# A change to a kernel

A Trainium2 kernel in Tile for eight cores. Each change is traced through the code before it is run; then its result is given, and at the end why.

## The inputs

From the reference program:

~~~python
kernel_name = 'mk_conv_preact_d2_conv_nchw256_f8a961'
~~~

The reference program's inputs, by name, type and shape, before any split over the cores:

~~~text
x: bfloat16 [4, 256, 64, 64]
L0_conv_Wq: bfloat16 [256, 256]
L0_conv_Wk: bfloat16 [256, 256, 2, 2]
L0_conv_Wv: bfloat16 [256, 256, 2, 2]
L0_conv_rel_h: bfloat16 [1, 8, 32, 1, 32]
L0_conv_rel_w: bfloat16 [1, 8, 32, 32, 1]
L1_conv_w_qkv: bfloat16 [768, 256]
L1_conv_b_qkv: bfloat16 [768]
L1_conv_w_pe: bfloat16 [256, 1, 7, 7]
L1_conv_b_pe: bfloat16 [256]
L1_conv_w_proj: bfloat16 [256, 256]
L1_conv_b_proj: bfloat16 [256]
~~~

## The kernel

This version passes the check below. Parts that the changes do not touch are left out, as marked.

~~~python
from collections import deque
import concourse.masks as masks
from concourse import bass, mybir
BF = mybir.dt.bfloat16
F32 = mybir.dt.float32
I32 = mybir.dt.int32
ACT = mybir.ActivationFunctionType
ALU = mybir.AluOpType
AX = mybir.AxisListType
RG = [list(range(8))]
SCALE = 32 ** -0.5
GN_EPS = 1e-5
VW = 34
PADW = 70
SWITCH = 0.109
EVAC = 1.0
STEP = 1.118
VROWS = 23
def input_shard_spec():
    return {
        "x": ("core_a", None, ("core_b", "hbm"), None),
        "L0_conv_rel_w": (None, None, None, ("core_b", "hbm"), None),
    }
class Unit:
    def __init__(self, layer, b):
        self.layer, self.b = layer, b
        self.K = self.q = self.V = None
class Kernel:
    def __init__(self, tc, ins, outs, sb, pp):
        self.tc, self.nc, self.ins, self.outs = tc, tc.nc, ins, outs
        self.sb, self.pp = sb, pp
        self.out_time = 0.0
        self.chains = []
        self.seq = 0
        self.free = {"bg": 0.0, "cv": 0.0}
        self.conv_open = False
        self.cols = 0.0
        self.now = 0.0
        self.mode = "full"
    def t(self, shape, dtype, name, bufs=1, tag=None):
        return self.sb.tile(shape, dtype, name=name, tag=tag or name, bufs=bufs)
    def bank_names(self):
        return ["bg"] if self.conv_open else ["bg", "cv"]
    def bg(self, shape=(128, 512), dtype=F32):
        self.last = min(self.bank_names(), key=lambda n: self.free[n])
        self.free[self.last] = self.now + 1e3
        return self.bgp.tile(list(shape), dtype, name=self.last, tag=self.last)
    def mm(self, out, lhsT, rhs, start, stop, rows=128):
        n = 1
        for d in rhs.shape[1:]:
            n *= d
        self.cols += n * rows / 128
        self.nc.tensor.matmul(out, lhsT=lhsT, rhs=rhs, start=start, stop=stop)
    def tr(self, out, src):
        self.cols += 128
        self.nc.tensor.transpose(out, src, self.ident[:])
    def setup(self):
        nc, ins = self.nc, self.ins
# ... lines 59 to 61 left out
        def slot(v, lo, hi):
            return nc.s_assert_within(v, lo, hi, skip_runtime_bounds_check_because=why)
# ... lines 64 to 71 left out
        self.xs = [self.t([128, 2, 1024], BF, f"xs{b}") for b in range(2)]
# ... lines 73 to 107 left out
        self.WqT = self.t([128, 2, 256], BF, "WqT")
        self.WpT = self.t([128, 2, 256], BF, "WpT")
        self.WqkvT = self.t([128, 2, 3, 256], BF, "WqkvT")
        sv = self.gn_stats(self.xs[0])
        ev = self.gn_gather(sv)
        for cc in range(2):
            for o in range(2):
                if cc + o == 0:
                    ps = self.hp.tile([128, 512], BF, name="h", tag="h")
# ... lines 117 to 121 left out
    def conv_w(self, dst, src, copies):
        for i in range(4):
            cc, t0 = i // 2, i % 2 * 2
            ps = self.hp.tile([128, 512], BF, name="h", tag="h")
            for tap in (t0, t0 + 1):
                for o in range(2):
                    c0 = (tap - t0) * 256 + o * 128
                    self.tr(ps[:, c0 : c0 + 128], src[:, o, :].rearrange("p (c t) -> p c t", t=4)[:, cc * 128 : cc * 128 + 128, tap])
            copies[i](dst[cc][:, t0 : t0 + 2, :].rearrange("p t o -> p (t o)"), ps[:])
    def setup_late(self, gate):
        nc, ins = self.nc, self.ins
# ... lines 133 to 136 left out
        self.xload(1, 1)
        nc.sync.dma_start(out=wqkv, in_=ins["L1_conv_w_qkv"].rearrange("(o p) c -> p o c", p=128))
        nc.sync.dma_start(out=wp, in_=ins["L1_conv_w_proj"].rearrange("(o p) c -> p o c", p=128))
        self.bqkv16 = self.t([128, 3, 2], BF, "bqkv16")
        self.bmisc16 = self.t([128, 2, 2], BF, "bmisc16")
        self.wst = self.t([128, 8, 2, 7], BF, "wst")
        nc.gpsimd.memset(self.wst[:], 0.0)
    def load_small(self):
        nc, ins = self.nc, self.ins
        for h in range(8):
            nc.sync.dma_start(
                out=self.bqkv16[32 * (h % 4) : 32 * (h % 4) + 32, :, h // 4],
                in_=ins["L1_conv_b_qkv"][96 * h : 96 * h + 96].rearrange("(t d) -> d t", t=3),
            )
        nc.sync.dma_start(out=self.bmisc16[:, 0, :], in_=ins["L1_conv_b_pe"].rearrange("(o p) -> p o", p=128))
        nc.sync.dma_start(out=self.bmisc16[:, 1, :], in_=ins["L1_conv_b_proj"].rearrange("(o p) -> p o", p=128))
        wpe = ins["L1_conv_w_pe"].rearrange("(j c) z y x -> c (j z) y x", c=32)
        for s in range(4):
            for g in range(2):
                if 4 * g + s < 7:
                    nc.sync.dma_start(out=self.wst[s : s + 125 : 4, :, g, :], in_=wpe[:, :, 4 * g + s, :])
    def xload(self, b, c):
        self.nc.sync.dma_start(
            out=self.xs[b][:, c, :],
            in_=self.ins["x"][b, c * 128 : (c + 1) * 128].rearrange("p h w -> p (h w)"),
        )
    def setup_l1(self):
        nc = self.nc
        wqkv, wp = self.raw
        def qkvw(cc):
            def f():
                bank = self.bg((128, 1024), BF)
                for o in range(6):
                    self.tr(bank[:, o * 128 : o * 128 + 128], wqkv[:, o, cc * 128 : cc * 128 + 128])
                nc.vector.tensor_copy(
                    self.WqkvT[:, cc].rearrange("p t (h d) -> p t h d", d=32),
                    bank[:, 0:768].rearrange("p (h t d) -> p t h d", t=3, d=32),
                )
            return f
        def projw():
            bank = self.bg((128, 1024), BF)
            for cc in range(2):
                for o in range(2):
                    self.tr(bank[:, cc * 256 + o * 128 : cc * 256 + o * 128 + 128], wp[:, o, cc * 128 : cc * 128 + 128])
            nc.vector.tensor_copy(self.WpT[:].rearrange("p c o -> p (c o)"), bank[:, 0:512])
        def biases():
            self.bqkv = self.t([128, 3, 2], F32, "bqkv")
            nc.vector.tensor_copy(self.bqkv[:], self.bqkv16[:])
            self.bmisc = self.t([128, 2, 2], F32, "bmisc")
            nc.vector.tensor_copy(self.bmisc[:], self.bmisc16[:])
            self.bcat = self.t([128, 2], F32, "bcat")
            nc.vector.tensor_add(self.bcat[:], self.bqkv[:, 2, :], self.bmisc[:, 0, :])
            self.m32 = self.t([128, 32], BF, "m32")
            with nc.allow_low_precision(reason="sum of one 1 and three 0"):
                nc.vector.tensor_reduce(self.m32[:], self.ident[:].rearrange("p (c s) -> p c s", s=4), axis=AX.X, op=ALU.add)
            self.Wc = self.t([128, 2, 14, 4, 32], BF, "Wc")
        def wc(o, j):
            return lambda: nc.gpsimd.tensor_tensor(
                self.Wc[:, o, :, j, :],
                self.m32[:].unsqueeze(1).to_broadcast([128, 14, 32]),
                self.wst[:, o * 4 + j].rearrange("p g x -> p (g x)").unsqueeze(2).to_broadcast([128, 14, 32]),
                op=ALU.mult,
            )
        items = [(0.01, None, self.load_small), (0.4, "both", qkvw(0)), (0.4, "both", qkvw(1)), (0.27, "both", projw), (0.01, None, biases)]
# ... lines 201 to 203 left out
        self.chain(3, items, 13.0)
    def allgather(self, dst, src):
        with self.tc.collective(replica_groups=RG, shared_outs=[dst], sems=1) as cc:
            (recv,) = cc.sems
            cc.remote_dma_broadcast_einops(dst, src, remote_sem=recv, repeat="R p f -> S p R f")
            cc.wait_inc(recv, 16, acquire=[dst])
    def gn_stats(self, src, st=None):
        nc = self.nc
        sv = self.t([128, 2, 2], F32, "gsv", 2)
        m2 = self.t([128, 2], F32, "gm2", 2)
        given = st is not None
        if not given:
            st = self.t([128, 2, 2, 6], F32, "gst", 2)
        for c in range(2):
            if not given:
                for h in range(2):
                    nc.vector.bn_stats(out=st[:, c, h, :], in_=src[:, c, h * 512 : (h + 1) * 512])
        for c in range(2):
            nc.vector.bn_aggr(out=sv[:, c, :], in_=st[:, c])
        nc.vector.tensor_mul(m2[:], sv[:, :, 0], sv[:, :, 0])
        nc.vector.tensor_add(sv[:, :, 1], sv[:, :, 1], m2[:])
        return sv
    def gn_gather(self, sv):
        ev = self.t([128, 8, 4], F32, "gev", 2)
        self.allgather(ev[:], sv[:].rearrange("p c s -> p (c s)"))
        return ev
    def gn_sum(self, ev):
        red = self.t([128, 4], F32, "gred", 2)
        self.nc.vector.tensor_reduce(
            red[:], ev[:, bass.ds(self.quad0, 4), :].rearrange("p r f -> p f r"), axis=AX.X, op=ALU.add
        )
        return red
    def gn_scale(self, red, act=False):
        nc = self.nc
        ps = self.hp.tile([128, 512], F32, name="h", tag="h") if act else self.bg()
# ... lines 239 to 271 left out
    def gn_apply(self, src, scale, nb):
        xn = self.t([128, 2, 1024], BF, "xn")
        for c in range(2):
            self.nc.vector.tensor_scalar(xn[:, c, :], src[:, c, :], scale[:, c : c + 1], nb[:, c : c + 1], ALU.mult, ALU.add)
        return xn
    def gn_apply_taps(self, src, scale, nb, act=False):
        nc = self.nc
        xt = [self.t([128, 4, 256], BF, f"xt{c}", 2) for c in range(2)]
# ... lines 280 to 287 left out
        return xt
    def l0_k(self, xt, u, o, ps, part=None):
        for cc in (0, 1) if part is None else (part,):
            for tap in range(4):
                self.mm(
                    ps, self.WkT[cc][:, tap, o * 128 : o * 128 + 128], xt[cc][:, tap, :], (cc, tap) == (0, 0), (cc, tap) == (1, 3)
                )
        if part != 0:
            self.nc.vector.tensor_tensor(u.kq[o][:], ps, self.pos[o][:].rearrange("p i j -> p (i j)"), op=ALU.add)
    def l0_send(self, u, what, o):
        src = (u.kq, u.vq)[what][o]
        ev = self.t([128, 8, 256], BF, "lev", 4)
        u.ev[what, o] = ev
        self.allgather(ev[:], src[:] if what == 0 else src[:].rearrange("p k f -> p (k f)"))
    def l0_take(self, u, what, o):
        ev = u.ev[what, o]
        for p in range(1, 4):
            src = ev[:, bass.ds(self.turn_slot[p], 1), :]
            if what == 0:
                self.nc.vector.tensor_copy(u.K[o][:, p * 256 : p * 256 + 256], src.rearrange("p s k -> p (s k)"))
            else:
                self.nc.vector.tensor_copy(
                    u.V[o][:, 2 * p : 2 * p + 2, :, 0:32], src.rearrange("p s (k h d) -> p (s k) h d", k=2, h=4)
                )
    def l0_v(self, xt, u, o, ps, part=None):
        for k in (0, 1) if part is None else (part,):
            n = 0
# ... lines 315 to 324 left out
    def new_v(self, u):
        u.V = [self.t([128, 8, 4, VW], BF, f"V{o}", 2) for o in range(2)]
        for o in range(2):
            self.nc.gpsimd.memset(u.V[o][:, :, :, 32:VW], 1.0)
    def l0_q(self, xt, u, o, a, ps, act=False):
        for cc in range(2):
            self.mm(
                ps,
                self.WqT[:, cc, o * 128 : o * 128 + 128],
                xt[cc][:, 2 * a : 2 * a + 2, :].rearrange("p b k -> p (b k)"),
                cc == 0,
                cc == 1,
            )
        dst = u.q[o][:].rearrange("p (i a j b) -> p a b i j", i=8, a=2, j=32, b=2)[:, a]
        src = ps.rearrange("p (b i j) -> p b i j", b=2, i=8)
        if act:
            self.nc.scalar.copy(dst, src)
        else:
            self.nc.vector.tensor_copy(dst, src)
    def new_qk(self, u):
        u.q = [self.t([128, 1024], BF, f"q{o}", 2) for o in range(2)]
        u.K = [self.t([128, 1024], BF, f"K{o}", 2) for o in range(2)]
    def new_l0(self, u):
        u.kq = [self.t([128, 256], BF, f"kq{o}", 2) for o in range(2)]
        u.vq = [self.t([128, 2, 128], BF, f"vq{o}", 2) for o in range(2)]
        u.ev = {}
        u.ready = 0
        self.new_qk(u)
        self.new_v(u)
    def l0_items(self, u, box, o):
        bank = {}
        def k(part):
            def f():
                if part == 0:
                    bank["k"] = self.bg()[:, 0:256]
                self.l0_k(box["xt"], u, o, bank["k"], part)
                if part:
                    self.l0_send(u, 0, o)
            return f
        def v(part):
            def f():
                if part == 0:
                    bank["v"] = self.bg((128, 2, 128))[:]
                self.l0_v(box["xt"], u, o, bank["v"], part)
                if part:
                    self.l0_send(u, 1, o)
            return f
        def q(a):
            return lambda: self.l0_q(box["xt"], u, o, a, self.bg()[:])
        def take():
            self.l0_take(u, 0, o)
            self.l0_take(u, 1, o)
            u.ready += 1
        work = [(0.53, "open", k(0)), (0.53, "close", k(1)), (0.53, "open", v(0)), (0.53, "close", v(1))]
        return work + [(0.53, "both", q(0)), (0.53, "both", q(1)), 5.5, (0.01, None, take)]
    def proj_rows(self, out, WT, col0, xn, half, bias):
        ps = self.bg()[:]
        for cc in range(2):
            self.mm(ps, WT(cc)[:, col0 : col0 + 128], xn[:, cc, half * 512 : half * 512 + 512], cc == 0, cc == 1)
        src = ps if len(out.shape) == 2 else ps.rearrange("p (r w) -> p r w", w=out.shape[-1])
        self.nc.vector.tensor_scalar(out, src, bias, None, ALU.add)
    def chain(self, prio, items, delay=0.0):
        self.chains.append([prio, self.seq, self.now + delay, deque(items)])
        self.seq += 1
    def cost(self, item, mode):
        return item[0] + (SWITCH if item[0] > 0.02 and mode != self.mode else 0.0)
    def allowed(self, item):
        kind = item[1]
        if kind in ("open", "both") and min(self.free[n] for n in self.bank_names()) > self.now:
            return False
        if kind == "conv" and not self.conv_open and self.free["cv"] > self.now:
            return False
        return len(item) < 4 or item[3]()
    def run_bg(self, deadline, conv):
        while True:
            pick = None
            for ch in sorted(self.chains, key=lambda c: (c[0], c[1])):
                while ch[3] and isinstance(ch[3][0], float) and ch[2] <= self.now:
                    ch[2] = self.now + ch[3].popleft()
                if not ch[3] or ch[2] > self.now or (ch[3][0][1] == "conv") != conv and ch[3][0][0] > 0.02:
                    continue
                if self.allowed(ch[3][0]):
                    pick = ch
                    break
            self.chains = [c for c in self.chains if c[3]]
            if pick is None:
                return
            item = pick[3][0]
            mode = "col" if conv else "full"
            c = self.cost(item, mode)
            if self.now + c > deadline:
                return
            pick[3].popleft()
            end = self.now + c
            item[2]()
            self.now = end
            if item[0] > 0.02:
                self.mode = mode
            if item[1] in ("close", "both"):
                self.free[pick[4] if len(pick) > 4 else self.last] = end + EVAC
            if item[1] == "open":
                if len(pick) > 4:
                    pick[4] = self.last
                else:
                    pick.append(self.last)
            if conv and not self.conv_open:
                self.free["cv"] = end + EVAC
    def drain_bg(self, pred):
        while pred() and self.chains:
            self.now += 0.5
            self.run_bg(1e9, False)
            self.run_bg(1e9, True)
    def prep_l0(self, u):
        box = {}
        def stats():
            box["ev"] = self.gn_gather(self.gn_stats(self.xs[u.b]))
        def total():
            box["red"] = self.gn_sum(box["ev"])
        def scales():
            box["sc"] = self.gn_scale(box["red"])
        def norm():
            box["xt"] = self.gn_apply_taps(self.xs[u.b], *box["sc"])
            self.new_l0(u)
        self.chain(1, [(0.01, None, stats), 5.5, (0.01, None, total), 2.0, (0.06, "both", scales), 6.0, (0.01, None, norm), 3.0] + self.l0_items(u, box, 0) + self.l0_items(u, box, 1), 10.0)
    def prep_l1(self, u, x1, st):
        nc = self.nc
        u.x1 = x1
        u.done = 0
        box = {}
        u.cat = self.t([128, 2, 1024], BF, "cat", 2)
        u.have = {}
        u.ready = 0
        u.conv_left = 4
        u.halo_time = 1e9
        def stats():
            box["ev"] = self.gn_gather(self.gn_stats(x1, st))
        def total():
            box["red"] = self.gn_sum(box["ev"])
        def scales():
            box["sc"] = self.gn_scale(box["red"])
        def norm():
            box["xn"] = self.gn_apply(x1, *box["sc"])
            self.new_qk(u)
            self.new_v(u)
            u.vp = self.t([128, 2, VROWS * PADW], BF, "vpad", 2)
            nc.gpsimd.memset(u.vp[:], 0.0)
        def vt(o, half):
            def f():
                dst = u.vp[:, o, :].rearrange("p (r w) -> p r w", w=PADW)[:, 3 + 8 * half : 11 + 8 * half, 3:67]
                self.proj_rows(dst, lambda cc: self.WqkvT[:, cc, 2], o * 128, box["xn"], half, self.bqkv[:, 2, o : o + 1])
            return f
        def qk(t, o, half):
            def f():
                self.proj_rows(
                    (u.q, u.K)[t][o][:, half * 512 : half * 512 + 512],
                    lambda cc: self.WqkvT[:, cc, t],
                    o * 128,
                    box["xn"],
                    half,
                    self.bqkv[:, t, o : o + 1],
                )
                u.ready += 1
            return f
        def v(pair):
            def f():
                ps = self.bg((128, 2, 256))
                for k in range(2):
                    n0 = (2 * pair + k) * 128
                    for cc in range(2):
                        self.mm(ps[:, k, :], box["xn"][:, cc, n0 : n0 + 128], self.WqkvT[:, cc, 2], cc == 0, cc == 1)
                for o in range(2):
                    nc.vector.tensor_copy(
                        u.V[o][:, 2 * pair : 2 * pair + 2, :, 0:32],
                        ps[:, :, o * 128 : o * 128 + 128].rearrange("p k (h d) -> p k h d", d=32),
                    )
                u.ready += 1
            return f
        vr = lambda o: u.vp[:, o, :].rearrange("p (r w) -> p r w", w=PADW)
        def halo_send():
            send = self.t([128, 2, 2, 192], BF, "hsend")
            for o in range(2):
                nc.vector.tensor_copy(send[:, 0, o, :].rearrange("p (r w) -> p r w", w=64), vr(o)[:, 3:6, 3:67])
                nc.vector.tensor_copy(send[:, 1, o, :].rearrange("p (r w) -> p r w", w=64), vr(o)[:, 16:19, 3:67])
            box["hev"] = ev = self.t([128, 10, 768], BF, "hev")
            nc.gpsimd.memset(ev[:, 0, :], 0.0)
            nc.gpsimd.memset(ev[:, 9, :], 0.0)
            self.allgather(ev[:, 1:9, :], send[:].rearrange("p e o f -> p (e o f)"))
            u.halo_time = self.now + 8.0
# ... lines 513 to 521 left out
        def stack(o):
            def f():
                if o == 0:
                    u.S = self.t([128, 2, 4, 20 * PADW], BF, "big")
                for j in range(4):
                    nc.sync.dma_start(out=u.S[:, o, j, :], in_=self.windows(u.vp[32 * j : 32 * j + 32, o, :]))
            return f
        def conv(o, half):
            bank = {}
            def part(k0, k1):
                def f():
                    if k0 == 0:
                        self.conv_open = True
                        bank["t"] = self.bgp.tile([128, 512], F32, name="cv", tag="cv")
                    ps = bank["t"]
                    for k in range(k0, k1):
                        g, dx = divmod(k, 7)
                        for j in range(4):
                            src = u.S[:, o, j, :].rearrange("p (r w) -> p r w", w=PADW)
                            self.mm(
                                ps[32 * j : 32 * j + 32, :].rearrange("p (r w) -> p r w", w=64),
                                self.Wc[:, o, k, j, :],
                                src[:, 8 * half + 4 * g : 8 * half + 4 * g + 8, dx : dx + 64],
                                k == 0,
                                k == 13,
                            )
                    if k1 == 14:
                        self.conv_open = False
                        u.conv_left -= 1
                        for qb in (2 * half, 2 * half + 1):
                            self.add_cat(u, o, qb, ps[:, (qb % 2) * 256 : (qb % 2) * 256 + 256], self.bcat[:, o : o + 1])
                return f
            return [(0.263, "conv", part(k, k + 1)) for k in range(14)]
        items = [(0.01, None, stats), 4.5, (0.01, None, total), 2.0, (0.06, "both", scales), 5.5, (0.01, None, norm), 2.0]
        for o in range(2):
            for half in range(2):
                items.append((0.53, "both", vt(o, half)))
        items += [2.0, (0.01, None, halo_send)]
        for t, o, half in ((1, 0, 0), (0, 0, 0), (1, 0, 1), (0, 0, 1), (1, 1, 0), (1, 1, 1), (0, 1, 0), (0, 1, 1)):
            items.append((0.53, "both", qk(t, o, half)))
        for pair in range(4):
            items.append((0.53, "both", v(pair)))
        self.chain(1, items, 1.0)
        prev = u.prev
        items = [(0.01, None, halo_take, lambda: self.now >= u.halo_time), 1.0]
        items += [(0.01, None, stack(0), lambda: prev is None or prev.conv_left == 0), (0.01, None, stack(1)), 9.5]
        items += [i for half in range(2) for o in range(2) for i in conv(o, half)]
        self.chain(4, items, 1.0)
    def windows(self, src):
        ap = [list(d) for d in src.ap]
        return bass.AP(tensor=src.tensor, offset=src.offset, ap=[ap[0], [PADW, 4], [1, 20 * PADW]])
    def add_cat(self, u, o, qb, src, bias):
        nc = self.nc
        dst = u.cat[:, o, qb * 256 : qb * 256 + 256]
        if (o, qb) not in u.have:
            u.have[o, qb] = 1
            if bias is None:
                nc.vector.tensor_copy(dst, src)
            else:
                nc.vector.tensor_scalar(dst, src, bias, None, ALU.add)
            return
        u.have[o, qb] = 2
        if bias is None:
            nc.vector.tensor_add(dst, src, dst)
        else:
            nc.vector.scalar_tensor_tensor(dst, src, bias, dst, op0=ALU.add, op1=ALU.add)
        if all(u.have.get((c, qb)) == 2 for c in range(2)):
            box = {}
            self.chain(
                2,
                [(0.53, "both", lambda: self.out_piece(u, qb, box), lambda: self.now >= self.out_time), 6.5, (0.01, None, lambda: self.store(u, qb, box))],
                0.7,
            )
    def out_piece(self, u, qb, box):
        nc = self.nc
        self.out_time = self.now + 7.5
        ps = self.bg((128, 2, 256))
        ob = self.t([128, 2, 256], BF, "ob", 3)
        for oo in range(2):
            for cc in range(2):
                self.mm(
                    ps[:, oo, :], self.WpT[:, cc, oo * 128 : oo * 128 + 128], u.cat[:, cc, qb * 256 : qb * 256 + 256],
                    cc == 0, cc == 1,
                )
        for oo in range(2):
            nc.vector.scalar_tensor_tensor(
                ob[:, oo, :], ps[:, oo, :], self.bmisc[:, 1, oo : oo + 1], u.x1[:, oo, qb * 256 : qb * 256 + 256],
                op0=ALU.add, op1=ALU.add,
            )
        box["og"] = self.t([128, 8, 512], BF, "og", 2)
        self.allgather(box["og"][:], ob[:].rearrange("p o n -> p (o n)"))
    def store(self, u, qb, box):
        og = box["og"]
        for g in range(2):
            for oo in range(2):
                dst = self.outs[0][2 * g + u.b, oo * 128 : oo * 128 + 128].rearrange("p (i r) w -> p i r w", i=4)
                self.nc.sync.dma_start(
                    out=dst[:, :, 4 * qb : 4 * qb + 4, :].rearrange("p i r w -> p i (r w)"),
                    in_=og[:, 4 * g : 4 * g + 4, oo * 256 : oo * 256 + 256],
                )
    def job_done(self, u, qb, o, acc):
        nc = self.nc
        a4 = acc[:, 0 : 8 * 33].rearrange("p (n f) -> p n f", f=33)
        rec = self.t([128, 8], F32, "rec", 4)
        at = self.t([128, 2, 128], BF, "at", 4)
        nc.vector.reciprocal(rec[:].unsqueeze(2), a4[:, :, 32:33])
        nc.vector.tensor_tensor(
            at[:].rearrange("p q (h d) -> p (q h) d", d=32),
            a4[:, :, 0:32],
            rec[:].unsqueeze(2).to_broadcast([128, 8, 32]),
            op=ALU.mult,
        )
        def turn():
            ps = self.bg((128, 1024), BF)
            for qc in range(2):
                self.tr(ps[:, qc * 128 : qc * 128 + 128], at[:, qc, :])
            if u.layer == 0:
                x1 = u.x1[:, o, qb * 256 : qb * 256 + 256]
                nc.vector.tensor_tensor(x1, ps[:, 0:256], self.xs[u.b][:, o, qb * 256 : qb * 256 + 256], op=ALU.add)
                nc.vector.bn_stats(out=u.st[:, o, qb, :], in_=x1)
            else:
                self.add_cat(u, o, qb, ps[:, 0:256], None)
            u.done += 1
            if u.done == 8 and u.layer == 0:
                self.prep_l1(u.next, u.x1, u.st)
        self.chain(0, [(0.14, "both", turn)], 1.1)
    def qk(self, tiles, sc):
        for kk in range(2):
            for n, (j, u, qb, o, kp, h) in enumerate(tiles):
                if u.layer == 0 and kp == 0:
                    key = u.kq[o][32 * h : 32 * h + 32, kk * 128 : kk * 128 + 128]
                else:
                    k0 = (2 * kp + kk) * 128
                    key = u.K[o][32 * h : 32 * h + 32, k0 : k0 + 128]
                self.mm(sc[:, n, kk * 256 : kk * 256 + 256], key, u.q[o][32 * h : 32 * h + 32, qb * 256 : qb * 256 + 256], True, True, rows=32)
    def av(self, tile, p, n):
        j, u, qb, o, kp, h = tile
        if (kp, h) == (0, 0):
            self.acc = self.accp.tile([128, 512], F32, name="acc")
# ... lines 661 to 675 left out
    def head(self, A0):
# ... lines 677 to 679 left out
        ev = self.setup()
# ... lines 681 to 691 left out
        xt = self.gn_apply_taps(self.xs[0], scale, nb, act=True)
# ... lines 693 to 695 left out
        h = lambda: self.hp.tile([128, 512], F32, name="h", tag="h")[:]
        self.l0_k(xt, A0, 0, h()[:, 0:256])
        self.l0_send(A0, 0, 0)
        self.l0_q(xt, A0, 0, 0, h())
        self.l0_q(xt, A0, 0, 1, h(), act=True)
        return xt
    def run(self):
        units = [Unit(0, 0), Unit(0, 1), Unit(1, 0), Unit(1, 1)]
        A0, B0, A1, B1 = units
        A0.next, B0.next = A1, B1
        A1.prev, B1.prev = None, A1
        for u in (A0, B0):
            u.x1 = self.t([128, 2, 1024], BF, f"x1_{u.b}")
            u.st = self.t([128, 2, 4, 6], F32, f"st_{u.b}")
            u.done = 0
        with self.tc.psum_pool(name="hp", bufs=8) as hp:
            self.hp = hp
            xt = self.head(A0)
        with (
            self.tc.psum_pool(name="scp", bufs=1) as self.sc,
            self.tc.psum_pool(name="accp", bufs=1) as self.accp,
            self.tc.psum_pool(name="bgp", bufs=1) as self.bgp,
        ):
            self.attention(units, xt)
    def attention(self, units, xt):
        nc = self.nc
        A0, B0, A1, B1 = units
# ... lines 723 to 726 left out
        tiles = [(j,) + jobs[j] + (kp, h) for j, kp in order for h in range(4)]
        steps, i = [], 0
        while i < len(tiles):
            w = 3 if len(steps) % 2 == 0 else 2
            steps.append(tiles[i : i + w])
            i += w
        def need(j, u, o):
            if u.layer:
                return 12
            return 0 if (u is A0 and o == 0) else o + 1
        pend = []
        cur = 0
# ... lines 739 to 741 left out
        ends = []
        self.acc = None
        def weighted(s, deadline):
            nonlocal cur, acc_free
            pend.sort(key=lambda e: e[0][0])
            while pend:
                tl, pt, k, s0 = pend[0]
                if tl[0] != cur or ends[s0] + 0.2 > self.now or acc_free > self.now:
                    return
                if tl[1] is A0 and tl[4] > 0 and s < take_v:
                    return
                c = 0.1 + (SWITCH if self.mode != "full" else 0.0)
                if self.now + c > deadline and len(pend) < 22:
                    return
                self.now += c
                self.mode = "full"
                pend.pop(0)
                if self.av(tl, pt, k):
                    cur += 1
                    acc_free = self.now + 0.95
                    return
        A0.ready = 1
        for s, tl in enumerate(steps):
# ... lines 765 to 770 left out
            if s % 2 == 0:
                sc = self.sc.tile([128, 3, 512], F32, name="scA", tag="scA")
                p = self.pp.tile([128, 3, 512], BF, name="pA", tag="pA")
            else:
                sc = self.sc.tile([128, 2, 512], F32, name="scB", tag="scB")
                p = self.pp.tile([128, 2, 512], BF, name="pB", tag="pB")
# ... lines 777 to 795 left out
            if s == take_k:
                self.l0_take(A0, 0, 0)
            if s == take_v:
                self.l0_take(A0, 1, 0)
            deadline = ends[s] - 0.2 - 0.262 - SWITCH
            if s % 2 == 0 or len(pend) > 14:
                weighted(s, deadline)
            else:
                self.run_bg(deadline, True)
            self.run_bg(deadline, False)
            weighted(s, deadline)
            deficit = max(-800, min(2000, deficit + 1.05e3 * (ends[s] - (ends[s - 1] if s else start)) - self.cols))
# ... lines 808 to 820 left out
        self.drain_bg(lambda: True)
def kernel(tc, ins, outs):
    with (
        tc.sbuf_pool(name="sb", bufs=1) as sb,
        tc.sbuf_pool(name="pp", bufs=6) as pp,
        tc.manual_schedule(),
    ):
        Kernel(tc, ins, outs, sb, pp).run()
~~~

## The check

Each version is built for the chip and then run in the instruction-level simulator with its race detector on. The run must end, and the outputs must be finite and agree with the reference within bounds. A version can fail by a data race, a semaphore race, a deadlock, NaN or inf, wrong values, a read of memory that it has not written, or a refusal by the build. The simulator fills memory that was never written with NaN and refuses most reads of bytes that still belong to an earlier tile. Tile gives a tile its slot at its first write; tiles of one tag take their slots in the order in which the code first writes them, while other ready work may be reordered; a deadlock over slots is found when the kernel is built.

## Change 1, to the kernel above

~~~diff
--- before.py
+++ after.py
@@ -12,9 +12,12 @@
 GN_EPS = 1e-5
 VW = 34
 PADW = 70
+PAIR = ("open", "close")
+DV_GAP = 0.95
+LATE = 0.05
 SWITCH = 0.109
 EVAC = 1.0
-STEP = 1.118
+PE_DX = 3
 VROWS = 23
 def input_shard_spec():
     return {
@@ -140,6 +143,7 @@
         self.bqkv16 = self.t([128, 3, 2], BF, "bqkv16")
         self.bmisc16 = self.t([128, 2, 2], BF, "bmisc16")
         self.wst = self.t([128, 8, 2, 7], BF, "wst")
+        self.wdv16 = self.t([128, 2, 3, 7], BF, "wdv16")
         nc.gpsimd.memset(self.wst[:], 0.0)
     def load_small(self):
         nc, ins = self.nc, self.ins
@@ -150,6 +154,9 @@
             )
         nc.sync.dma_start(out=self.bmisc16[:, 0, :], in_=ins["L1_conv_b_pe"].rearrange("(o p) -> p o", p=128))
         nc.sync.dma_start(out=self.bmisc16[:, 1, :], in_=ins["L1_conv_b_proj"].rearrange("(o p) -> p o", p=128))
+        nc.sync.dma_start(
+            out=self.wdv16[:], in_=ins["L1_conv_w_pe"].rearrange("(o c) z y x -> c (o z) y x", c=128)[:, :, 4:7, :]
+        )
         wpe = ins["L1_conv_w_pe"].rearrange("(j c) z y x -> c (j z) y x", c=32)
         for s in range(4):
             for g in range(2):
@@ -186,6 +193,8 @@
             nc.vector.tensor_copy(self.bmisc[:], self.bmisc16[:])
             self.bcat = self.t([128, 2], F32, "bcat")
             nc.vector.tensor_add(self.bcat[:], self.bqkv[:, 2, :], self.bmisc[:, 0, :])
+            self.wdv = self.t([128, 2, 3, 7], F32, "wdv")
+            nc.vector.tensor_copy(self.wdv[:], self.wdv16[:])
             self.m32 = self.t([128, 32], BF, "m32")
             with nc.allow_low_precision(reason="sum of one 1 and three 0"):
                 nc.vector.tensor_reduce(self.m32[:], self.ident[:].rearrange("p (c s) -> p c s", s=4), axis=AX.X, op=ALU.add)
@@ -296,7 +305,7 @@
             self.nc.vector.tensor_tensor(u.kq[o][:], ps, self.pos[o][:].rearrange("p i j -> p (i j)"), op=ALU.add)
     def l0_send(self, u, what, o):
         src = (u.kq, u.vq)[what][o]
-        ev = self.t([128, 8, 256], BF, "lev", 4)
+        ev = self.t([128, 8, 256], BF, "lev", 3)
         u.ev[what, o] = ev
         self.allgather(ev[:], src[:] if what == 0 else src[:].rearrange("p k f -> p (k f)"))
     def l0_take(self, u, what, o):
@@ -326,15 +335,12 @@
         u.V = [self.t([128, 8, 4, VW], BF, f"V{o}", 2) for o in range(2)]
         for o in range(2):
             self.nc.gpsimd.memset(u.V[o][:, :, :, 32:VW], 1.0)
-    def l0_q(self, xt, u, o, a, ps, act=False):
+    def l0_q(self, xt, u, o, a, b, ps):
         for cc in range(2):
             self.mm(
-                ps,
-                self.WqT[:, cc, o * 128 : o * 128 + 128],
-                xt[cc][:, 2 * a : 2 * a + 2, :].rearrange("p b k -> p (b k)"),
-                cc == 0,
-                cc == 1,
+                ps[:, b * 256 : b * 256 + 256], self.WqT[:, cc, o * 128 : o * 128 + 128], xt[cc][:, 2 * a + b, :], cc == 0, cc == 1
             )
+    def l0_q_read(self, u, o, a, ps, act=False):
         dst = u.q[o][:].rearrange("p (i a j b) -> p a b i j", i=8, a=2, j=32, b=2)[:, a]
         src = ps.rearrange("p (b i j) -> p b i j", b=2, i=8)
         if act:
@@ -369,20 +375,36 @@
                 if part:
                     self.l0_send(u, 1, o)
             return f
-        def q(a):
-            return lambda: self.l0_q(box["xt"], u, o, a, self.bg()[:])
+        def q(a, b):
+            def f():
+                if b == 0:
+                    bank["q"] = self.bg()[:]
+                self.l0_q(box["xt"], u, o, a, b, bank["q"])
+                if b:
+                    self.l0_q_read(u, o, a, bank["q"])
+            return f
         def take():
             self.l0_take(u, 0, o)
             self.l0_take(u, 1, o)
             u.ready += 1
         work = [(0.53, "open", k(0)), (0.53, "close", k(1)), (0.53, "open", v(0)), (0.53, "close", v(1))]
-        return work + [(0.53, "both", q(0)), (0.53, "both", q(1)), 5.5, (0.01, None, take)]
-    def proj_rows(self, out, WT, col0, xn, half, bias):
-        ps = self.bg()[:]
-        for cc in range(2):
-            self.mm(ps, WT(cc)[:, col0 : col0 + 128], xn[:, cc, half * 512 : half * 512 + 512], cc == 0, cc == 1)
-        src = ps if len(out.shape) == 2 else ps.rearrange("p (r w) -> p r w", w=out.shape[-1])
-        self.nc.vector.tensor_scalar(out, src, bias, None, ALU.add)
+        return work + [(0.263, kind, q(a, b)) for a in range(2) for b, kind in enumerate(PAIR)] + [5.5, (0.01, None, take)]
+    def rows(self, out, WT, col0, xn, half, bias):
+        bank = {}
+        def part(i):
+            def f():
+                if i == 0:
+                    bank["ps"] = self.bg()[:]
+                ps = bank["ps"]
+                n0 = half * 512 + i * 256
+                for cc in range(2):
+                    self.mm(ps[:, i * 256 : i * 256 + 256], WT(cc)[:, col0 : col0 + 128], xn()[:, cc, n0 : n0 + 256], cc == 0, cc == 1)
+                if i:
+                    dst = out()
+                    src = ps if len(dst.shape) == 2 else ps.rearrange("p (r w) -> p r w", w=dst.shape[-1])
+                    self.nc.vector.tensor_scalar(dst, src, bias(), None, ALU.add)
+            return f
+        return [(0.263, PAIR[i], part(i)) for i in range(2)]
     def chain(self, prio, items, delay=0.0):
         self.chains.append([prio, self.seq, self.now + delay, deque(items)])
         self.seq += 1
@@ -427,7 +449,7 @@
                     pick[4] = self.last
                 else:
                     pick.append(self.last)
-            if conv and not self.conv_open:
+            if item[1] == "conv" and not self.conv_open:
                 self.free["cv"] = end + EVAC
     def drain_bg(self, pred):
         while pred() and self.chains:
@@ -455,6 +477,7 @@
         u.have = {}
         u.ready = 0
         u.conv_left = 4
+        u.dv, u.dv_done = {}, set()
         u.halo_time = 1e9
         def stats():
             box["ev"] = self.gn_gather(self.gn_stats(x1, st))
@@ -468,37 +491,38 @@
             self.new_v(u)
             u.vp = self.t([128, 2, VROWS * PADW], BF, "vpad", 2)
             nc.gpsimd.memset(u.vp[:], 0.0)
+        xn = lambda: box["xn"]
         def vt(o, half):
-            def f():
-                dst = u.vp[:, o, :].rearrange("p (r w) -> p r w", w=PADW)[:, 3 + 8 * half : 11 + 8 * half, 3:67]
-                self.proj_rows(dst, lambda cc: self.WqkvT[:, cc, 2], o * 128, box["xn"], half, self.bqkv[:, 2, o : o + 1])
-            return f
+            return self.rows(
+                lambda: u.vp[:, o, :].rearrange("p (r w) -> p r w", w=PADW)[:, 3 + 8 * half : 11 + 8 * half, 3:67],
+                lambda cc: self.WqkvT[:, cc, 2], o * 128, xn, half, lambda: self.bqkv[:, 2, o : o + 1],
+            )
         def qk(t, o, half):
-            def f():
-                self.proj_rows(
-                    (u.q, u.K)[t][o][:, half * 512 : half * 512 + 512],
-                    lambda cc: self.WqkvT[:, cc, t],
-                    o * 128,
-                    box["xn"],
-                    half,
-                    self.bqkv[:, t, o : o + 1],
-                )
-                u.ready += 1
-            return f
+            return self.rows(
+                lambda: (u.q, u.K)[t][o][:, half * 512 : half * 512 + 512],
+                lambda cc: self.WqkvT[:, cc, t], o * 128, xn, half, lambda: self.bqkv[:, t, o : o + 1],
+            ) + [(0.0, None, count)]
+        def count():
+            u.ready += 1
         def v(pair):
-            def f():
-                ps = self.bg((128, 2, 256))
-                for k in range(2):
+            bank = {}
+            def part(k):
+                def f():
+                    if k == 0:
+                        bank["ps"] = self.bg((128, 2, 256))
+                    ps = bank["ps"]
                     n0 = (2 * pair + k) * 128
                     for cc in range(2):
                         self.mm(ps[:, k, :], box["xn"][:, cc, n0 : n0 + 128], self.WqkvT[:, cc, 2], cc == 0, cc == 1)
-                for o in range(2):
-                    nc.vector.tensor_copy(
-                        u.V[o][:, 2 * pair : 2 * pair + 2, :, 0:32],
-                        ps[:, :, o * 128 : o * 128 + 128].rearrange("p k (h d) -> p k h d", d=32),
-                    )
-                u.ready += 1
-            return f
+                    if k:
+                        for o in range(2):
+                            nc.vector.tensor_copy(
+                                u.V[o][:, 2 * pair : 2 * pair + 2, :, 0:32],
+                                ps[:, :, o * 128 : o * 128 + 128].rearrange("p k (h d) -> p k h d", d=32),
+                            )
+                        u.ready += 1
+                return f
+            return [(0.263, PAIR[k], part(k)) for k in range(2)]
         vr = lambda o: u.vp[:, o, :].rearrange("p (r w) -> p r w", w=PADW)
         def halo_send():
             send = self.t([128, 2, 2, 192], BF, "hsend")
@@ -526,6 +550,21 @@
                 for j in range(4):
                     nc.sync.dma_start(out=u.S[:, o, j, :], in_=self.windows(u.vp[32 * j : 32 * j + 32, o, :]))
             return f
+        def taps(o, half):
+            def tap(y, x):
+                def f():
+                    first = (y, x) == (4, PE_DX)
+                    if first:
+                        u.dv[o, half] = self.t([128, 512], F32, "dv", 2)
+                    dst = u.dv[o, half][:].rearrange("p (r w) -> p r w", w=64)
+                    src = vr(o)[:, 8 * half + y : 8 * half + y + 8, x : x + 64]
+                    w = self.wdv[:, o, y - 4, x : x + 1]
+                    if first:
+                        nc.vector.tensor_scalar(dst, src, w, self.bcat[:, o : o + 1], ALU.mult, ALU.add)
+                    else:
+                        nc.vector.scalar_tensor_tensor(dst, src, w, dst, op0=ALU.mult, op1=ALU.add)
+                return f
+            return [i for y in (4, 5, 6) for x in range(PE_DX, 7) for i in ((0.0, None, tap(y, x)), DV_GAP)]
         def conv(o, half):
             bank = {}
             def part(k0, k1):
@@ -543,73 +582,101 @@
                                 self.Wc[:, o, k, j, :],
                                 src[:, 8 * half + 4 * g : 8 * half + 4 * g + 8, dx : dx + 64],
                                 k == 0,
-                                k == 13,
+                                k == 6 + PE_DX,
                             )
-                    if k1 == 14:
+                    if k1 == 7 + PE_DX:
                         self.conv_open = False
                         u.conv_left -= 1
-                        for qb in (2 * half, 2 * half + 1):
-                            self.add_cat(u, o, qb, ps[:, (qb % 2) * 256 : (qb % 2) * 256 + 256], self.bcat[:, o : o + 1])
+                        self.add_conv(u, o, half, ps)
                 return f
-            return [(0.263, "conv", part(k, k + 1)) for k in range(14)]
+            return [(0.263, "conv", part(k, k + 1)) for k in range(7 + PE_DX)]
         items = [(0.01, None, stats), 4.5, (0.01, None, total), 2.0, (0.06, "both", scales), 5.5, (0.01, None, norm), 2.0]
         for o in range(2):
             for half in range(2):
-                items.append((0.53, "both", vt(o, half)))
-        items += [2.0, (0.01, None, halo_send)]
-        for t, o, half in ((1, 0, 0), (0, 0, 0), (1, 0, 1), (0, 0, 1), (1, 1, 0), (1, 1, 1), (0, 1, 0), (0, 1, 1)):
-            items.append((0.53, "both", qk(t, o, half)))
+                items += vt(o, half)
+        items += [1.5, (0.01, None, halo_send)]
+        for t, half in ((1, 0), (0, 0), (1, 1), (0, 1)):
+            items += qk(t, 0, half)
         for pair in range(4):
-            items.append((0.53, "both", v(pair)))
+            items += v(pair)
+        for t, half in ((1, 0), (0, 0), (1, 1), (0, 1)):
+            items += qk(t, 1, half)
         self.chain(1, items, 1.0)
         prev = u.prev
         items = [(0.01, None, halo_take, lambda: self.now >= u.halo_time), 1.0]
         items += [(0.01, None, stack(0), lambda: prev is None or prev.conv_left == 0), (0.01, None, stack(1)), 9.5]
-        items += [i for half in range(2) for o in range(2) for i in conv(o, half)]
+        for half in range(2):
+            for o in range(2):
+                part = conv(o, half)
+                items += part[:-1]
+                items.append(part[-1] + (lambda o=o, half=half: (o, half) in u.dv_done,))
         self.chain(4, items, 1.0)
+        items = [(0.0, None, lambda: None, lambda: self.now >= u.halo_time + 1.5)]
+        for half in range(2):
+            for o in range(2):
+                items += taps(o, half) + [(0.0, None, lambda o=o, half=half: u.dv_done.add((o, half)))]
+        self.chain(5, items, 1.0)
     def windows(self, src):
         ap = [list(d) for d in src.ap]
         return bass.AP(tensor=src.tensor, offset=src.offset, ap=[ap[0], [PADW, 4], [1, 20 * PADW]])
-    def add_cat(self, u, o, qb, src, bias):
-        nc = self.nc
-        dst = u.cat[:, o, qb * 256 : qb * 256 + 256]
-        if (o, qb) not in u.have:
-            u.have[o, qb] = 1
-            if bias is None:
-                nc.vector.tensor_copy(dst, src)
-            else:
-                nc.vector.tensor_scalar(dst, src, bias, None, ALU.add)
-            return
-        u.have[o, qb] = 2
-        if bias is None:
-            nc.vector.tensor_add(dst, src, dst)
+    def add_conv(self, u, o, half, ps):
+        dst = u.cat[:, o, half * 512 : half * 512 + 512]
+        dv = u.dv[o, half]
+        old = [qb for qb in (2 * half, 2 * half + 1) if (o, qb) in u.have]
+        if old:
+            self.nc.vector.tensor_add(dv[:], ps[:], dv[:])
+            for qb in (2 * half, 2 * half + 1):
+                c = slice(qb * 256, qb * 256 + 256)
+                d = dv[:, (qb % 2) * 256 : (qb % 2) * 256 + 256]
+                if qb in old:
+                    self.nc.vector.tensor_add(u.cat[:, o, c], d, u.cat[:, o, c])
+                else:
+                    self.nc.vector.tensor_copy(u.cat[:, o, c], d)
         else:
-            nc.vector.scalar_tensor_tensor(dst, src, bias, dst, op0=ALU.add, op1=ALU.add)
+            self.nc.vector.tensor_add(dst, ps[:], dv[:])
+        for qb in (2 * half, 2 * half + 1):
+            self.added(u, o, qb)
+    def add_attn(self, u, qb, ps):
+        dst = u.cat[:, :, qb * 256 : qb * 256 + 256]
+        src = ps.rearrange("p (o n) -> p o n", o=2)
+        old = [o for o in range(2) if (o, qb) in u.have]
+        if len(old) == 2:
+            self.nc.vector.tensor_add(dst, src, dst)
+        for o in range(2):
+            if len(old) < 2:
+                if o in old:
+                    self.nc.vector.tensor_add(dst[:, o], src[:, o], dst[:, o])
+                else:
+                    self.nc.vector.tensor_copy(dst[:, o], src[:, o])
+            self.added(u, o, qb)
+    def added(self, u, o, qb):
+        u.have[o, qb] = u.have.get((o, qb), 0) + 1
         if all(u.have.get((c, qb)) == 2 for c in range(2)):
             box = {}
+            go = lambda: self.now >= self.out_time
             self.chain(
                 2,
-                [(0.53, "both", lambda: self.out_piece(u, qb, box), lambda: self.now >= self.out_time), 6.5, (0.01, None, lambda: self.store(u, qb, box))],
+                [(0.263, "open", lambda: self.out_half(u, qb, 0, box), go), (0.263, "close", lambda: self.out_half(u, qb, 1, box))]
+                + [6.5, (0.01, None, lambda: self.store(u, qb, box))],
                 0.7,
             )
-    def out_piece(self, u, qb, box):
-        nc = self.nc
-        self.out_time = self.now + 7.5
-        ps = self.bg((128, 2, 256))
-        ob = self.t([128, 2, 256], BF, "ob", 3)
-        for oo in range(2):
-            for cc in range(2):
-                self.mm(
-                    ps[:, oo, :], self.WpT[:, cc, oo * 128 : oo * 128 + 128], u.cat[:, cc, qb * 256 : qb * 256 + 256],
-                    cc == 0, cc == 1,
+    def out_half(self, u, qb, oo, box):
+        if oo == 0:
+            self.out_time = self.now + 7.5
+            box["ps"] = self.bg((128, 2, 256))
+        ps = box["ps"]
+        for cc in range(2):
+            self.mm(
+                ps[:, oo, :], self.WpT[:, cc, oo * 128 : oo * 128 + 128], u.cat[:, cc, qb * 256 : qb * 256 + 256], cc == 0, cc == 1
+            )
+        if oo:
+            ob = self.t([128, 2, 256], BF, "ob", 3)
+            for i in range(2):
+                self.nc.vector.scalar_tensor_tensor(
+                    ob[:, i, :], ps[:, i, :], self.bmisc[:, 1, i : i + 1], u.x1[:, i, qb * 256 : qb * 256 + 256], op0=ALU.add, op1=ALU.add
                 )
-        for oo in range(2):
-            nc.vector.scalar_tensor_tensor(
-                ob[:, oo, :], ps[:, oo, :], self.bmisc[:, 1, oo : oo + 1], u.x1[:, oo, qb * 256 : qb * 256 + 256],
-                op0=ALU.add, op1=ALU.add,
-            )
-        box["og"] = self.t([128, 8, 512], BF, "og", 2)
-        self.allgather(box["og"][:], ob[:].rearrange("p o n -> p (o n)"))
+            box["og"] = self.t([128, 8, 512], BF, "og", 2)
+            self.allgather(box["og"][:], ob[:].rearrange("p o n -> p (o n)"))
     def store(self, u, qb, box):
         og = box["og"]
         for g in range(2):
@@ -623,28 +690,33 @@
         nc = self.nc
         a4 = acc[:, 0 : 8 * 33].rearrange("p (n f) -> p n f", f=33)
         rec = self.t([128, 8], F32, "rec", 4)
-        at = self.t([128, 2, 128], BF, "at", 4)
+        second = qb % 2 if u.layer == 0 else o
+        if not second:
+            u.at = self.t([128, 4, 128], BF, "at", 3)
+        at = u.at
         nc.vector.reciprocal(rec[:].unsqueeze(2), a4[:, :, 32:33])
         nc.vector.tensor_tensor(
-            at[:].rearrange("p q (h d) -> p (q h) d", d=32),
+            at[:, 2 * second : 2 * second + 2, :].rearrange("p q (h d) -> p (q h) d", d=32),
             a4[:, :, 0:32],
             rec[:].unsqueeze(2).to_broadcast([128, 8, 32]),
             op=ALU.mult,
         )
+        if not second:
+            return
         def turn():
             ps = self.bg((128, 1024), BF)
-            for qc in range(2):
-                self.tr(ps[:, qc * 128 : qc * 128 + 128], at[:, qc, :])
+            for i in range(4):
+                self.tr(ps[:, i * 128 : i * 128 + 128], at[:, i, :])
             if u.layer == 0:
-                x1 = u.x1[:, o, qb * 256 : qb * 256 + 256]
-                nc.vector.tensor_tensor(x1, ps[:, 0:256], self.xs[u.b][:, o, qb * 256 : qb * 256 + 256], op=ALU.add)
-                nc.vector.bn_stats(out=u.st[:, o, qb, :], in_=x1)
+                n = slice((qb - 1) * 256, (qb + 1) * 256)
+                nc.vector.tensor_tensor(u.x1[:, o, n], ps[:, 0:512], self.xs[u.b][:, o, n], op=ALU.add)
+                nc.vector.bn_stats(out=u.st[:, o, qb // 2, :], in_=u.x1[:, o, n])
             else:
-                self.add_cat(u, o, qb, ps[:, 0:256], None)
+                self.add_attn(u, qb, ps[:, 0:512])
             u.done += 1
-            if u.done == 8 and u.layer == 0:
+            if u.done == 4 and u.layer == 0:
                 self.prep_l1(u.next, u.x1, u.st)
-        self.chain(0, [(0.14, "both", turn)], 1.1)
+        self.chain(0, [(0.27, "both", turn)], 1.1)
     def qk(self, tiles, sc):
         for kk in range(2):
             for n, (j, u, qb, o, kp, h) in enumerate(tiles):
@@ -696,8 +768,11 @@
         h = lambda: self.hp.tile([128, 512], F32, name="h", tag="h")[:]
         self.l0_k(xt, A0, 0, h()[:, 0:256])
         self.l0_send(A0, 0, 0)
-        self.l0_q(xt, A0, 0, 0, h())
-        self.l0_q(xt, A0, 0, 1, h(), act=True)
+        for a in range(2):
+            ps = h()
+            for b in range(2):
+                self.l0_q(xt, A0, 0, a, b, ps)
+            self.l0_q_read(A0, 0, a, ps, act=a == 1)
         return xt
     def run(self):
         units = [Unit(0, 0), Unit(0, 1), Unit(1, 0), Unit(1, 1)]
@@ -706,7 +781,7 @@
         A1.prev, B1.prev = None, A1
         for u in (A0, B0):
             u.x1 = self.t([128, 2, 1024], BF, f"x1_{u.b}")
-            u.st = self.t([128, 2, 4, 6], F32, f"st_{u.b}")
+            u.st = self.t([128, 2, 2, 6], F32, f"st_{u.b}")
             u.done = 0
         with self.tc.psum_pool(name="hp", bufs=8) as hp:
             self.hp = hp
@@ -732,7 +807,7 @@
             i += w
         def need(j, u, o):
             if u.layer:
-                return 12
+                return 8 if o == 0 else 12
             return 0 if (u is A0 and o == 0) else o + 1
         pend = []
         cur = 0
@@ -797,7 +872,7 @@
                 self.l0_take(A0, 0, 0)
             if s == take_v:
                 self.l0_take(A0, 1, 0)
-            deadline = ends[s] - 0.2 - 0.262 - SWITCH
+            deadline = ends[s] - 0.2 - 0.262 - SWITCH + LATE
             if s % 2 == 0 or len(pend) > 14:
                 weighted(s, deadline)
             else:
~~~

### Trace

1. Hunks in order:
- Constants: `STEP` goes; `PAIR`, `DV_GAP`, `LATE`, `PE_DX = 3` arrive.
- `wdv16` [128,2,3,7] BF is loaded by DMA; `wdv` is its F32 copy in `biases`.
- `lev` drops from 4 to 3 slots.
- `l0_q` splits into 256-column halves, with `l0_q_read` apart; `proj_rows` becomes `rows`, an open/close pair; `v(pair)` and the output projection split likewise.
- In a conv pass `run_bg` frees `cv` only after a "conv" item.
- `taps` adds a DVE convolution into `dv` (F32, 2 slots); the PE convolution keeps 10 of 14 steps.
- `add_cat` becomes `add_conv`, `add_attn`, `added`.
- `at` becomes [128,4,128] with 3 slots, shared by two jobs; `turn` makes four transposes; `st` becomes [128,2,2,6]; `done` counts to 4.
- `need` is 8 or 12; the deadline grows by 0.05.

2. Does the tap split cover 7x7 once? PE step `g, dx = divmod(k, 7)`: k = 0..6 is g = 0, dx 0..6, rows y 0..3 through the four-row windows. k = 7..9 is g = 1, dx 0..2, rows 4..6; row 7 is the zero left by `memset(self.wst[:], 0.0)`. DVE does y 4..6, x 3..6, 12 taps. The sum is 28 + 9 + 12 = 49. The stop flag is `k == 6 + PE_DX` = 9, and the close test `k1 == 7 + PE_DX` = 10 meets the last part. Complete.

3. DVE reads: rows `8 * half + y` to +8, at most 8 + 6 + 8 = 22 of 23; columns to 6 + 64 = 70 of 70. PE windows start at row 8*half + 4*g plus s, so the row offset agrees. The weight is `wdv[:, o, y - 4, x]`, loaded as `[:, :, 4:7, :]` with channel o*128 + c, the channel order of vp's partitions. The first tap writes `dv` with bcat added, so nothing reads it unwritten; later taps read and write it in place, element on element. All are SBUF operands starting at partition 0, and the two pointer scalars are both F32.

4. Are halo rows in `vp` when the taps read them? `halo_take` is priority 4, allowed at `halo_time`; the tap chain is priority 5, allowed at `halo_time + 1.5`. Any pass allowing the latter picks the former first, and if its 0.01 exceeds the deadline `run_bg` returns altogether. So `halo_take` is written earlier and Tile orders the reads. The write itself is in `halo_take`, left out.

5. Does `wdv` precede the taps? `load_small` is the first item of the setup_l1 chain and `biases` the fifth, priority 3 with delay 13. The taps need a finished A0 and a halo exchange, and `rows` uses `bqkv`, made in the same `biases`. The old code had that order need too. It closes.

6. PSUM halves: `rows` part 0 writes columns 0:256 with start and stop, part 1 columns 256:512. The Trainium skill's PSUM page says a first matmul clears the bank's written bits, not data. The first half is a finished group, so its sums stay. The same holds for q, v and `out_half`. In conv each j is its own 32-partition quadrant, so four starts do not disturb each other.

7. Can a bank be taken while a pair is open? `bg` sets `free[last] = now + 1e3`; the chain records `pick[4] = self.last` at open and frees it at close. Conv needs `free["cv"] <= now` when not open. Under the old test a None item in a conv pass could have freed a held `cv`; the new test `item[1] == "conv"` removes that. A "both" after an "open" would use a stale `pick[4]`: prep_l1 has "both" only in `scales`, before any open; in l0_items q is now a pair; in the two halves of prep_l0 every item that takes a bank is half of a pair. Closed.

8. Can an open pair or open conv never close? A "close" has no condition and needs no bank. The final conv part waits on `dv_done`, set by None items that need no PE bank. While conv is open, `bg` remains for others. In `drain_bg` time grows 0.5 per pass, so gaps expire. No scheduler loop hangs.

9. Slots of `dv`: two, four tiles per unit. The third tile's first write must follow the last read of the first in `add_conv`, else DVE waits on its own later instruction. No condition in `taps` holds it back, so timing decides. Taps begin 1.5 after the halo; 12 taps at 0.95 is 11.4, so the third tile comes near 1.5 + 22.8 = 24.3 and the fourth near 35.7. Conv begins near 1.0 + 9.5 = 10.5 and must finish 10 parts by 24.3 and 20 by 35.7. Parts cost 0.263 plus a switch, in odd steps, ahead of full-mode work. At two parts per odd step and about 2.4 per step pair, 10 parts take 12 and end near 22.5, 20 near 34.5. That meets the dates narrowly; one part per odd step would miss. The step ends and rates are in attention, left out, so this remains open: a possible build deadlock.

10. Does B1 compete for `dv` with A1? B1's taps start after B0's last turn, a projection and a halo of about 8. The A1 taps take about 47 from A1's halo, and one unit's attention is 128 tiles, near 51 steps or more than 55. So A1's chain ends first, with conv following its last `dv_done` by its own pace.

11. `lev` with 3 slots: A0 sends K0 in head, V0, K1 and V1 later. V1 as fourth needs a free slot, which `l0_take(A0, 0, 0)` gives back. `take_k` and the start of A0's o = 1 chain are left out. In B0, two sends are followed by a take 5.5 after, so at most two are live. The A0 case depends on unseen lines.

12. `at` pairs: layer 0 uses `qb % 2`, layer 1 uses o. A correct pair needs qb inner for layer 0 and o inner for layer 1; the job order is left out. Given pairs, four transposes fill columns 0..511 of a 1024-wide BF bank, 2 KiB. bn_stats over 512 gives two equal records, as in the direct path. Four turns per unit match `done == 4`.

13. `have` counting: `added` fires when both o reach 2, which only the last increment can do. `add_attn` computes `old` before adding; mixed cases copy or add per o. `need` for layer 1: first come qk o=0 (4) and v (4), 8; then o=1, 12. The item order matches.

14. `og`: starts are 7.5 apart, the store 6.5 after close, two slots; a third gather starts at least 15 after the first. Fine.

15. Space: `lev` −4096, `dv` +4096, `at` +1024, `wdv16` and `wdv` about +250, `st` −192. Net about 1.1 KiB; the total cannot be formed.

16. Forecast: no certain fault follows. The riskiest new access is the third `dv` tile's first write, closed only by the pacing in step 9; `lev` at 3 is the next. Arithmetic, banks and ordering all close, so a pass is likelier, with a slot deadlock as the main alternative.

Verdict before the run: it passes the check (chance of passing: 62 in 100).

### Result

The version deadlocked.

~~~text
concourse.bass_interp.DeadlockException: Deadlock detected!
Tile big_4458 (needed by I-4459, InstDMACopy from kernel.py::551) is waiting for a slot of tag 'big' (without tag= or offset=, a tile's tag is its name) of pool 'sb' (bufs=1); all of that tag's slots are held by big_2500.
Tile dv_4034 (needed by I-4035, InstTensorScalarPtr from kernel.py::563) is waiting for a slot of tag 'dv' (without tag= or offset=, a tile's tag is its name) of pool 'sb' (bufs=2); all of that tag's slots are held by dv_3424, dv_3949.
Tile cv_4103 (needed by I-4104, InstMatmult from kernel.py::56) is waiting for a slot of tag 'cv' (without tag= or offset=, a tile's tag is its name) of pool 'bgp' (bufs=1); all of that tag's slots are held by cv_3508.
If the tiles on a line above must be live at the same time, raise bufs= for their tag or give some of them another tag.
Core 0, ins I-4036, InstTensorScalarPtr from kernel.py::565 deadlocked waiting for instruction I-4035, InstTensorScalarPtr from kernel.py::563 to start in instruction I-4036
Core 0, ins I-4048, InstTensorTensor from kernel.py::627 deadlocked waiting for instruction I-4036, InstTensorScalarPtr from kernel.py::565 to start in instruction I-4048
Core 0, ins I-4049, InstTensorTensor from kernel.py::632 deadlocked waiting for instruction I-4048, InstTensorTensor from kernel.py::627 to complete in instruction I-4049
Core 0, ins I-4050, InstTensorCopy from kernel.py::634 deadlocked waiting for instruction I-4048, InstTensorTensor from kernel.py::627 to complete in instruction I-4050
Core 0, ins I-4050, InstTensorCopy from kernel.py::634 deadlocked waiting for instruction I-4049, InstTensorTensor from kernel.py::632 to start in instruction I-4050
Core 0, ins I-4086, InstTensorCopy from kernel.py::519 deadlocked waiting for instruction I-4050, InstTensorCopy from kernel.py::634 to start in instruction I-4086
[cut]
~~~

## Trying a fix

Step 9 found this fault. Tile dv_4034 belongs to I-4035, the first tap; dv_3424 and dv_3949 hold both slots, and the release needs I-4048, the conv close's `tensor_add`, behind I-4036 and I-4035. The cv_4103 and big_4458 lines likely follow; the message is cut.

~~~diff
--- before.py
+++ after.py
@@ -565,5 +565,7 @@
                         nc.vector.scalar_tensor_tensor(dst, src, w, dst, op0=ALU.mult, op1=ALU.add)
                 return f
-            return [i for y in (4, 5, 6) for x in range(PE_DX, 7) for i in ((0.0, None, tap(y, x)), DV_GAP)]
+            room = lambda: (u.prev is None or u.prev.conv_left == 0) and len(u.dv) + u.conv_left < 6
+            gate = lambda y, x: (room,) if (y, x) == (4, PE_DX) else ()
+            return [i for y in (4, 5, 6) for x in range(PE_DX, 7) for i in ((0.0, None, tap(y, x)) + gate(y, x), DV_GAP)]
         def conv(o, half):
             bank = {}
~~~

Live `dv` tiles number `len(u.dv) - (4 - u.conv_left)`, so the gate writes a third only after the first one's close. Group n waits for close n-2, and close n for the taps of n, so no circle forms; the test on `u.prev` keeps B1 from taking slots that A1 needs. Slots and space are unchanged. Later taps shift the order of banks and `cat` additions, and `at` pairing, `lev` and the values remain untested, yet their printed logic closes. Chance of passing: 83 in 100.

The patched version passed the check.

The run confirms that gating first taps removes the deadlock; the patched version was not run on a chip. The patch cures the fault, but adds more order than two slots need: the `u.prev` test holds B1's taps until all four A1 convs close, though B1 could take a free slot once A1's fourth `dv` tile has been first written. With a shared count of live tiles instead, B1 must still not fill both slots while A1 needs one, since B1's convs, which would free them, wait in `stack(0)` for A1's. No run tested the two tests in `room` apart. The other lines of the change stay, and no other place to mend shows.

## Why change 1 failed

A tile takes its slot at its first write, by the rule given under the check, and VectorE's queue keeps the emitted order. The write that needs a slot must therefore be emitted after the last read that frees one. Before the change no `dv` existed: `add_cat` took the conv sum straight from PSUM, so only the conv bank had to be released.

On a chip. The build stops while the instructions are being ordered, so no program exists and nothing reaches a chip.

The trace in hindsight. Step 9 found the right place and mechanism, noting that "No condition in `taps` holds it back, so timing decides", then supplied a rate of two conv parts per odd step without deriving it. Printed code tells against leaning on that rate: `run_bg(deadline, True)` runs only in the `else` of `if s % 2 == 0 or len(pend) > 14`, each conv item must fit `deadline`, and a new conv must find `free["cv"]` expired, while closed `cv` also serves `bg`. Taps cost 0.0 and can go out in either kind of `run_bg` call, on their own 0.95 gaps. The message does not name the unit of dv_4034, so it does not show whether one unit's third live tile, as in step 9, or the competition of step 10 filled the slots; the mechanism is the same.

Step 10 took conv to follow "by its own pace", the same unproved assumption. Its claim that A1's taps end before B1's begin has no condition behind it either: B1's `stack(0)` waits for `prev.conv_left == 0`, but B1's taps wait only for B1's own halo. The message suggests that the two chains overlapped, since I-4036, a later tap, directly follows the first tap I-4035, while taps of one chain are `DV_GAP` apart. A count kept per unit would not bound such an overlap, which is why the patched version also tests `u.prev`.

Step 16 then said that ordering "all close", contradicting step 9. Step 8 was right about the Python loop, but that loop ending says nothing of slots. The second suspicion, `lev` with 3 slots, is unchanged in the patched version, which passed.

To carry over. When a change adds a tile whose writer and releasing reader sit in separately paced chains, look for a condition that limits live tiles to `bufs`. If only estimated pacing keeps the release ahead of the next first write, count the slot deadlock as unclosed.
